# A change to a kernel

A Trainium2 kernel in raw Bass. Each change is traced through the code before it is run; then its result is given, and at the end why.

## The inputs

From the reference program:

~~~python
kernel_name = 'mk_conv_seq_d4_conv_nhwc256_r2_e030a0'
~~~

The reference program's inputs, by name, type and shape:

~~~text
x: float32 [4, 64, 128, 128]
L0_conv_w1: float32 [16, 64]
L0_conv_bn1_gamma: float32 [16]
L0_conv_bn1_beta: float32 [16]
L0_conv_bn1_mean: float32 [16]
L0_conv_bn1_var: float32 [16]
L0_conv_x_min: float32 [16, 4]
L0_conv_x_max: float32 [16, 4]
L0_conv_y_min: float32 [16, 4]
L0_conv_y_max: float32 [16, 4]
L0_conv_bn2_gamma: float32 [64]
L0_conv_bn2_beta: float32 [64]
L0_conv_bn2_mean: float32 [64]
L0_conv_bn2_var: float32 [64]
L1_conv_ln1_w: float32 [4, 64]
L1_conv_ln1_b: float32 [4, 64]
L1_conv_ln2_w: float32 [4, 64]
L1_conv_ln2_b: float32 [4, 64]
L1_conv_w1: float32 [4, 2, 64, 64]
L1_conv_w2: float32 [4, 2, 64, 64]
L1_conv_b1: float32 [4, 2, 64]
L1_conv_b2: float32 [4, 2, 64]
L1_conv_mlp_w1: float32 [4, 64, 256]
L1_conv_mlp_b1: float32 [4, 256]
L1_conv_mlp_w2: float32 [4, 256, 64]
L1_conv_mlp_b2: float32 [4, 64]
L2_conv_w1: float32 [16, 64]
L2_conv_bn1_gamma: float32 [16]
L2_conv_bn1_beta: float32 [16]
L2_conv_bn1_mean: float32 [16]
L2_conv_bn1_var: float32 [16]
L2_conv_x_min: float32 [16, 4]
L2_conv_x_max: float32 [16, 4]
L2_conv_y_min: float32 [16, 4]
L2_conv_y_max: float32 [16, 4]
L2_conv_bn2_gamma: float32 [64]
L2_conv_bn2_beta: float32 [64]
L2_conv_bn2_mean: float32 [64]
L2_conv_bn2_var: float32 [64]
L3_conv_w1: float32 [16, 64]
L3_conv_bn1_gamma: float32 [16]
L3_conv_bn1_beta: float32 [16]
L3_conv_bn1_mean: float32 [16]
L3_conv_bn1_var: float32 [16]
L3_conv_x_min: float32 [16, 4]
L3_conv_x_max: float32 [16, 4]
L3_conv_y_min: float32 [16, 4]
L3_conv_y_max: float32 [16, 4]
L3_conv_bn2_gamma: float32 [64]
L3_conv_bn2_beta: float32 [64]
L3_conv_bn2_mean: float32 [64]
L3_conv_bn2_var: float32 [64]
~~~

## The kernel

This version passes the check below. Parts that the changes do not touch are left out, as marked.

~~~python
from contextlib import ExitStack
import numpy as np
import concourse.bass as bass
from concourse import mybir
F32 = mybir.dt.float32
F16 = mybir.dt.float16
I32 = mybir.dt.int32
ALU = mybir.AluOpType
ACT = mybir.ActivationFunctionType
AX = mybir.AxisListType
P = 128
B, C = 4, 64
NB = 4
K = C // NB
HALF = P // 2
L = 4
HID = 256
HC = HID // P
KW = P // 2 + 1
THR = 0.01
BANK = 512
BN1_EPS, BN2_EPS, LN_EPS = 1e-5, 1e-3, 1e-5
DELTA, IDENT, DFT_W, COS, SIN, IDFT_W, CENTRE, N_CONST = range(8)
def constants():
    n = np.arange(P)
    out = np.zeros((N_CONST, P, P))
    out[DELTA] = n[None, :] - n[:, None]
    out[IDENT] = np.eye(P)
    turn = 2 * np.pi * (np.outer(n, n) % P) / P
    out[COS], out[SIN] = np.cos(turn), np.sin(turn)
    out[DFT_W][:, :KW] = np.cos(turn[:, :KW]) / P
    out[DFT_W][:, KW:] = -np.sin(turn[:, 1:KW - 1]) / P
    out[IDFT_W][:HALF] = 2 * np.cos(turn[:HALF]) / P
    out[IDFT_W][0] = 1 / P
    out[IDFT_W][HALF] = np.cos(turn[HALF]) / P
    out[IDFT_W][HALF + 1:] = -2 * np.sin(turn[1:HALF]) / P
    for h in range(2):
        out[CENTRE][h * C:(h + 1) * C, h * C:(h + 1) * C] = np.eye(C) - 1 / C
    return out.astype(np.float32)
def chain(eng, sem, count, ins):
# ... lines 41 to 48 stand in the diff
        def psum(name):
            return ctx.enter_context(nc.psum_tensor(f"{tag}_{name}", [P, BANK], F32))
# ... lines 51 to 312 stand in the diff
HB = 8
BLOCKS = P // HB
STRIP = 2
SH = HB * STRIP
STRIPS = BLOCKS // STRIP
LOADS = 4
AHEAD = 3 * STRIP
W_SCALE = 64.0
ROOT_STEPS = 14
RSQRT_GUESS = 0x5F3759DF
# ... lines 323 to 328 left out
def root_step(nc, dve, step, n, view, j):
    V = nc.vector
    total, total_sq, v, r, mean = (view(q) for q in range(5))
    if j:
        dve.wait_ge(step, n[0])
    if j == 0:
        V.tensor_scalar(mean, total, 1.0 / C, None, ALU.mult)
        ins = V.scalar_tensor_tensor(out=v, in0=total, scalar=-1.0 / (C * C), in1=total, op0=ALU.mult, op1=ALU.mult)
    elif j == 1:
        ins = V.scalar_tensor_tensor(out=v, in0=total_sq, scalar=1.0 / C, in1=v, op0=ALU.mult, op1=ALU.add)
    elif j == 2:
        ins = V.tensor_scalar(v, v, 0.0, LN_EPS, ALU.max, ALU.add)
    elif j == 3:
        ins = V.tensor_scalar(r.bitcast(I32), v.bitcast(I32), 1, None, ALU.logical_shift_right)
    elif j == 4:
        ins = V.tensor_scalar(r.bitcast(I32), r.bitcast(I32), -1.0, float(RSQRT_GUESS), ALU.mult, ALU.add)
    elif j % 3 == 2:
        ins = V.tensor_tensor(total, r, r, ALU.mult)
    elif j % 3 == 0:
        ins = V.scalar_tensor_tensor(out=total, in0=total, scalar=-0.5, in1=v, op0=ALU.mult, op1=ALU.mult)
    else:
        ins = V.scalar_tensor_tensor(out=r, in0=total, scalar=1.5, in1=r, op0=ALU.add, op1=ALU.mult)
    n[0] += 1
    return ins.then_inc(step, 1)
def inverse_std(nc, dve, step, n, view):
    for j in range(ROOT_STEPS):
        root_step(nc, dve, step, n, view, j)
    dve.wait_ge(step, n[0])
# ... lines 357 to 362 left out
def afno_layers(nc, const, w, src, dst):
    with ExitStack() as ctx:
        def sb(name, shape, dtype=F32):
            return ctx.enter_context(nc.sbuf_tensor(f"a_{name}", shape, dtype))
        def sem(name):
            s = ctx.enter_context(nc.semaphore(f"a_{name}"))
            sems.append(s)
            return s
        sems = []
        bank = [ctx.enter_context(nc.psum_tensor(f"a_bank{i}", [P, BANK], F32)) for i in range(8)]
# ... lines 373 to 377 left out
        hidden = m2_flat[:, 0:8 * BANK].rearrange("p (r i n) -> p r i n", r=2, i=4)
        delta = m2_flat[:, 8 * BANK:10 * BANK].rearrange("p (r n) -> p r n", r=2)
        sq = m2_flat[:, 10 * BANK:10 * BANK + 2 * C * SH].rearrange("p (k c h) -> p k c h", k=2, c=C)
# ... lines 381 to 388 left out
        xc = sb("xc", [P, 2, C, HB])
# ... lines 390 to 395 left out
        ident, dft_w, cos, sin, idft_w, centre = (sb(n, [P, P]) for n in
                                                  ("ident", "dft_w", "cos", "sin", "idft_w", "centre"))
# ... lines 398 to 408 left out
        s_const, s_w, s_store, s_sums = sem("const"), sem("w"), sem("store"), sem("sums")
        s_part = [sem(f"part{i}") for i in range(LOADS)]
        s_step = sem("step")
        s_sq, s_sq_read, s_y = [sem("sq0"), sem("sq1")], [sem("sq_read0"), sem("sq_read1")], sem("y")
        s_wscaled, s_wfold, s_wready = sem("wscaled"), sem("wfold"), sem("wready")
        s_zero = sem("zero")
        s_fw, s_g_dve, s_g_act = sem("fw"), sem("g_dve"), sem("g_act")
        s_fh, s_xf, s_mix1, s_o1, s_mix2, s_o2 = (sem(n) for n in ("fh", "xf", "mix1", "o1", "mix2", "o2"))
        s_mag, s_top, s_masked, s_m = sem("mag"), sem("top"), sem("masked"), sem("m")
        s_ih, s_iy = sem("ih"), [sem("iy_dve"), sem("iy_act")]
        s_iw, s_x = sem("iw"), sem("x")
        s_root, s_xc, s_high, s_low = sem("root"), sem("xc"), sem("high"), sem("low")
        s_y2, s_tr, s_yc, s_up, s_hid, s_down, s_delta, s_back, s_xb, s_res = (
            sem(n) for n in ("y2", "tr", "yc", "up", "hid", "down", "delta", "back", "xb", "res"))
        def four(a):
            return a.rearrange("p (a b) -> p a b", a=4)
        with nc.Block() as block:
            @block.sync
            def _(sp):
                for t, i in ((ident, IDENT), (dft_w, DFT_W), (cos, COS), (sin, SIN), (idft_w, IDFT_W), (centre, CENTRE)):
                    sp.dma_start(t[:], const[i]).then_inc(s_const, 16)
                sp.wait_ge(s_const, 16 * 6)
            @block.vector
            def _(dve):
                dve.wait_ge(s_const, 16 * 6)
                nc.vector.tensor_copy(ident16[:], ident[:])
                nc.vector.memset(down[:], 0.0).then_inc(s_zero, 1)
                dve.wait_ge(s_zero, 1)
# ... lines 437 to 439 left out
        with nc.Fori(0, B) as b:
# ... lines 441 to 443 left out
                def _(sp):
                    for i, cs in enumerate(parts):
                        sp.dma_start(x[:, cs, :], src[b][:, cs, :]).then_inc(s_part[i], 16)
                @block.scalar
                def _(act):
                    for i, cs in enumerate(parts):
                        act.wait_ge(s_part[i], 16)
                        nc.scalar.activation(y[:, cs, :], x[:, cs, :], ACT.Square).then_inc(s_sq[0], 1)
                @block.vector
                def _(dve):
                    n = [0]
                    V = nc.vector
                    for i, cs in enumerate(parts):
                        dve.wait_ge(s_part[i], 16)
                        V.tensor_reduce(sums[:, 0, :, i], x[:, cs, :].rearrange("p c h -> p h c"), AX.X, ALU.add)
                        dve.wait_ge(s_sq[0], i + 1)
                        V.tensor_reduce(sums[:, 1, :, i], y[:, cs, :].rearrange("p c h -> p h c"), AX.X, ALU.add
                                        ).then_inc(s_sums, 1)
                    dve.wait_ge(s_sums, LOADS)
                    chain(dve, s_step, n, V.tensor_reduce(whole[:, 0:2, :], sums[:], AX.X, ALU.add))
                    inverse_std(nc, dve, s_step, n, lambda q: whole[:, q, :])
                    V.tensor_tensor(y[:], x[:], whole[:, 3, None, :].broadcast_to([P, C, P]), ALU.mult)
# ... lines 466 to 468 left out
            with nc.Fori(0, L) as l:
                with nc.Block() as block:
                    @block.sync
                    def _(sp):
                        with nc.allow_non_contiguous_dma("small weights"):
                            loads = []
                            for t, n in ((mix1, "w1"), (mix2, "w2")):
                                for rows in range(2):
                                    for cols in range(2):
                                        loads.append((t[rows * C:(rows + 1) * C, cols * C:(cols + 1) * C],
                                                      w[n][l, (rows + cols) % 2]))
                            loads.append((mix1_b[:], w["b1"][l].rearrange("r (c a) -> (r c) a", a=1)))
                            loads.append((mix2_b[:].rearrange("p r c -> p (r c)"),
                                          w["b2"][l].rearrange("r c -> (r c)").partition_broadcast(P)))
                            for t, n in ((ln1, "ln1"), (ln2, "ln2")):
                                for i in range(2):
                                    loads.append((t[i * C:(i + 1) * C, 0:1],
                                                  w[n + "_w"][l].rearrange("(c a) -> c a", a=1)))
                                loads.append((t[0:C, 1:2], w[n + "_b"][l].rearrange("(c a) -> c a", a=1)))
                            for i in range(2):
                                loads.append((up[i * C:(i + 1) * C, :], w["mlp_w1"][l]))
                            loads.append((up_b[:, 0:HC], w["mlp_b1"][l].rearrange("(j p) -> p j", p=P)))
                            for i in range(2):
                                loads.append((down[:, i, :, i * C:(i + 1) * C],
                                              w["mlp_w2"][l].rearrange("(j p) c -> p j c", p=P)))
                            loads.append((down_b[:], w["mlp_b2"][l].partition_broadcast(P)))
                            assert len(loads) == N_WLOAD
                            for o, i in loads:
                                sp.dma_start(o, i).then_inc(s_w, 16)
# ... lines 498 to 682 left out
                    def _(act):
                        A = nc.scalar.activation
# ... lines 685 to 767 left out
                    def _(pe):
                        M = nc.tensor.matmul
# ... lines 770 to 783 left out
                        for i in range(N_CHUNK + 2):
                            if i < N_CHUNK:
# ... lines 786 to 797 left out
                                mm.then_inc(s_fh, 1)
# ... lines 799 to 809 left out
                            if 0 <= j < N_CHUNK:
# ... lines 811 to 816 left out
                                mm.then_inc(s_mix2, 1)
                        pe.wait_ge(s_m, N_CHUNK)
                        for i in range(GROUPS):
                            if i >= 2:
                                pe.wait_ge(s_iy[i % 2], i // 2)
                            for c in range(4):
                                to = bank[i % 2][:, c * P:(c + 1) * P]
                                M(to, m1[:, 4 * i + c, :], cos[:], start=True, stop=False)
                                mm = M(to, m2[:, 4 * i + c, :], sin[:], start=False, stop=True)
                            mm.then_inc(s_ih, 1)
                        pe.wait_ge(s_iy[0], GROUPS // 2)
                        pe.wait_ge(s_iy[1], GROUPS // 2)
                        def inverse(i):
                            if i >= 2:
                                pe.wait_ge(s_x, inverse_before(i) + 1)
                            M(bank[inverse_bank(i)][:], idft_w[:], iy[:, :, i * HB:(i + 1) * HB], start=True, stop=True
                              ).then_inc(s_iw, 1)
                        def turn(i):
# ... lines 835 to 837 left out
                            for h in range(HB):
                                mm = nc.tensor.transpose(bank[2][:].bitcast(F16)[:, h * P:(h + 1) * P],
                                                         y2s[:, i % 2, h].rearrange("p r c -> p (r c)"), ident16[:])
                            mm.then_inc(s_tr, 1)
                        def mlp_up(i):
                            pe.wait_ge(s_yc, i + 1)
                            for j in range(4):
                                if i >= 1:
                                    pe.wait_ge(s_hid, 4 * (i - 1) + j + 1)
                                for part in range(2):
                                    mm = M(bank[4 + j][:], up_w[:, part, j % HC * P:(j % HC + 1) * P],
                                           yc[:, i % 2, j // HC * BANK:(j // HC + 1) * BANK], start=part == 0,
                                           stop=part == 1)
                                mm.then_inc(s_up, 1)
                        def mlp_down(i):
# ... lines 853 to 855 left out
                            for j in range(4):
                                mm = M(bank[3][:], down[:, j // HC, j % HC, :], hidden[:, i % 2, j, :], start=j == 0,
                                       stop=j == 3)
                            mm.then_inc(s_down, 1)
                        def turn_back(i):
                            pe.wait_ge(s_delta, i + 1)
                            pe.wait_ge(s_x, AHEAD)
                            if i >= 1:
                                pe.wait_ge(s_res, i)
                            for k in range(HB // 2):
                                mm = nc.tensor.transpose(bank[1][:, k * P:(k + 1) * P],
                                                         delta[:, i % 2, k * P:(k + 1) * P], ident[:])
                            mm.then_inc(s_back, 1)
# ... lines 869 to 882 left out
                for q in sems:
                    nc.gpsimd.sem_clear(q)
                nc.all_engine_barrier()
            with nc.Block() as block:
                @block.sync
                def _(sp):
                    sp.dma_start(dst[b], x[:]).then_inc(s_store, 16)
                    sp.wait_ge(s_store, 16)
            nc.gpsimd.sem_clear(s_store)
            nc.all_engine_barrier()
LAYER_INPUTS = {
    "L0_conv": ["w1", "bn1_gamma", "bn1_beta", "bn1_mean", "bn1_var", "x_min", "x_max", "y_min", "y_max",
                "bn2_gamma", "bn2_beta", "bn2_mean", "bn2_var"],
    "L1_conv": ["ln1_w", "ln1_b", "ln2_w", "ln2_b", "w1", "w2", "b1", "b2", "mlp_w1", "mlp_b1", "mlp_w2", "mlp_b2"],
}
LAYER_INPUTS["L2_conv"] = LAYER_INPUTS["L3_conv"] = LAYER_INPUTS["L0_conv"]
def build(nc, ins, out):
    const = ins["constants"]
    part = {t: {n: ins[f"{t}_{n}"] for n in names} for t, names in LAYER_INPUTS.items()}
    def scratch(name, shape):
        return nc.dram_tensor(name, shape, F32, kind="Internal").ap()
    turned = [scratch(f"turned{i}", [B, P, C, P]) for i in range(3)]
    z = [scratch(f"z{i}", [B, K, P, P]) for i in range(3)]
    x = ins["x"]
    def edges(w, p, q):
# ... lines 908 to 921 stand in the diff
    nc = bacc.Bacc("TRN2", target_bir_lowering=False, num_devices=1)
    names = ["x"] + [f"{t}_{n}" for t, ns in LAYER_INPUTS.items() for n in ns]
    arrays = {n: np.ascontiguousarray(inputs[n]) for n in names}
    arrays["constants"] = constants()
    aps = {n: nc.dram_tensor(f"in_{n}", a.shape, mybir.dt.from_np(a.dtype), kind="ExternalInput").ap()
           for n, a in arrays.items()}
    out = nc.dram_tensor("out", (B, C, P, P), F32, kind="ExternalOutput").ap()
    build(nc, aps, out)
    r = run_bass_kernel_spmd(nc, [{f"in_{n}": a for n, a in arrays.items()}], core_ids=[0])
    return r.results[0]["out"]
~~~

## The check

Each version is built for the chip and then run in the instruction-level simulator with its race detector on. The run must end, and the outputs must be finite and agree with the reference within bounds. A version can fail by a data race, a semaphore race, a deadlock, NaN or inf, wrong values, a read of memory that it has not written, or a refusal by the build. The simulator fills memory that was never written with NaN and refuses most reads of bytes that still belong to an earlier tile.

## Change 1, to the kernel above

~~~diff
--- before.py
+++ after.py
@@ -41,8 +41,7 @@
     count[0] += 1
     ins.then_inc(sem, 1)
     eng.wait_ge(sem, count[0])
-def box_layer(nc, tag, const, w, turns, src, dst, zd, K_UNROLL=8):
-    CH8 = HALF * P // BANK
+def box_layer(nc, tag, const, w, turns, src, dst, zd, s_par, s_z_out):
     with ExitStack() as ctx:
         def sb(name, shape):
             return ctx.enter_context(nc.sbuf_tensor(f"{tag}_{name}", shape, F32))
@@ -51,262 +50,338 @@
         def sem(name):
             return ctx.enter_context(nc.semaphore(f"{tag}_{name}"))
         banks = [psum(f"bank{i}") for i in range(8)]
+        z_banks = (3, 4, 6, 7)
         delta, ident = sb("delta", [P, P]), sb("ident", [P, P])
         edges = sb("edges", [P, 2, 2, C])
         bn2 = sb("bn2", [P, 4, C])
-        scale2, bias2, t2 = sb("scale2", [P, C]), sb("bias2", [P, C]), sb("t2", [P, 3, C])
+        affine, t2 = sb("affine", [P, 2, C]), sb("t2", [P, 3, C])
+        scale2, bias2 = affine[:, 0, :], affine[:, 1, :]
         bn1r = sb("bn1r", [P, 2, K])
         bn1c = sb("bn1c", [2 * K, 4])
         inv1 = sb("inv1", [P, K])
         inv1c, bias1 = sb("inv1c", [2 * K, 1]), sb("bias1", [2 * K, 2])
         w1t = sb("w1t", [P, K])
         w1bd = sb("w1bd", [P, 2 * K])
-        s_par, s_step, s_sqrt, s_var, s_w1 = (sem(x) for x in ("par", "step", "sqrt", "var", "w1"))
-        s_act0 = sem("act0")
-        s_x = [sem("x0"), sem("x1")]
-        s_z_mm, s_z_dve, s_z_act = sem("z_mm"), sem("z_dve"), sem("z_act")
-        s_z_out = [sem("z_out0"), sem("z_out1")]
-        def bc(a):
-            return a.partition_broadcast(P)
-        with ExitStack() as zctx:
-            xc = zctx.enter_context(nc.sbuf_tensor(f"{tag}_xc", [P, 2, HALF * P], F32))
-            zs = zctx.enter_context(nc.sbuf_tensor(f"{tag}_zs", [2 * K, 2, HALF * P], F32))
-            with nc.Block() as block:
-                @block.sync
-                def _(sp):
-                    par = [(delta[:], const[DELTA]), (ident[:], const[IDENT])]
-                    for ax, (hi, lo) in enumerate((("p_max", "p_min"), ("q_max", "q_min"))):
-                        for m, n in enumerate((hi, lo)):
-                            par.append((edges[:, ax, m, :], bc(w[n].rearrange("k n -> (k n)"))))
-                    for i, n in enumerate(("bn2_gamma", "bn2_beta", "bn2_mean", "bn2_var")):
-                        par.append((bn2[:, i, :], bc(w[n])))
-                    for i, n in enumerate(("bn1_gamma", "bn1_var")):
-                        par.append((bn1r[:, i, :], bc(w[n])))
-                    for i, n in enumerate(("bn1_gamma", "bn1_beta", "bn1_mean", "bn1_var")):
-                        for h in range(2):
-                            par.append((bn1c[h * K:(h + 1) * K, i:i + 1], w[n].rearrange("(k a) -> k a", a=1)))
-                    for h in range(2):
-                        par.append((w1t[h * C:(h + 1) * C, :], w["w1"].rearrange("k c -> c k")))
-                    assert len(par) == N_PAR
-                    def load(b):
-                        if b >= 2:
-                            sp.wait_ge(s_z_mm, CH8 * (b - 1))
-                        for h in range(2):
-                            sp.dma_start(xc[h * C:(h + 1) * C, b % 2, :].rearrange("c (p q) -> c p q", q=P),
-                                         src["half"](b, h)).then_inc(s_x[b % 2], 16)
-                    with nc.allow_non_contiguous_dma("small parameters"):
-                        for i, (o, j) in enumerate(par):
-                            sp.dma_start(o, j).then_inc(s_par, 16)
-                            if i == 11:
-                                load(0)
-                    for b in range(1, B):
-                        load(b)
-                @block.vector
-                def _(dve):
-                    n = [0]
-                    V = nc.vector
-                    dve.wait_ge(s_par, 16 * N_PAR)
-                    V.tensor_scalar(t2[:, 0, :], bn2[:, 3, :], BN2_EPS, None, ALU.add)
-                    V.tensor_scalar(inv1[:], bn1r[:, 1, :], BN1_EPS, None, ALU.add)
-                    V.tensor_scalar(inv1c[:], bn1c[:, 3:4], BN1_EPS, None, ALU.add)
-                    V.memset(w1bd[:], 0.0).then_inc(s_var, 1)
-                    dve.wait_ge(s_sqrt, 3)
-                    V.reciprocal(t2[:, 0, :], t2[:, 0, :])
-                    V.reciprocal(inv1[:], inv1[:])
-                    chain(dve, s_step, n, V.reciprocal(inv1c[:], inv1c[:]))
-                    V.tensor_tensor(t2[:, 0, :], t2[:, 0, :], bn2[:, 0, :], ALU.mult)
-                    V.tensor_tensor(inv1[:], inv1[:], bn1r[:, 0, :], ALU.mult)
-                    chain(dve, s_step, n, V.tensor_tensor(inv1c[:], inv1c[:], bn1c[:, 0:1], ALU.mult))
-                    for h in range(2):
-                        V.tensor_tensor(w1bd[h * C:(h + 1) * C, h * K:(h + 1) * K], w1t[h * C:(h + 1) * C, :],
-                                        inv1[h * C:(h + 1) * C, :], ALU.mult).then_inc(s_w1, 1)
-                    chain(dve, s_step, n, V.tensor_tensor(bias1[:, 0:1], inv1c[:], bn1c[:, 2:3], ALU.mult))
-                    V.tensor_tensor(bias1[:, 1:2], bn1c[:, 1:2], bias1[:, 0:1], ALU.subtract).then_inc(s_w1, 1)
-                    V.tensor_tensor(bias2[:], t2[:, 0, :], bn2[:, 2, :], ALU.mult)
-                    V.tensor_tensor(t2[:, 1, :], edges[:, 0, 0, :], edges[:, 0, 1, :], ALU.subtract)
-                    chain(dve, s_step, n, V.tensor_tensor(t2[:, 2, :], edges[:, 1, 0, :], edges[:, 1, 1, :],
-                                                          ALU.subtract))
-                    V.tensor_tensor(bias2[:], bn2[:, 1, :], bias2[:], ALU.subtract)
-                    chain(dve, s_step, n, V.tensor_tensor(t2[:, 1, :], t2[:, 1, :], t2[:, 2, :], ALU.mult))
-                    chain(dve, s_step, n, V.reciprocal(t2[:, 2, :], t2[:, 1, :]))
-                    V.tensor_tensor(scale2[:], t2[:, 0, :], t2[:, 2, :], ALU.mult)
-                    dve.wait_ge(s_w1, 3)
-                    for b in range(B):
-                        for j in range(0, CH8, 2):
-                            t = b * CH8 + j
-                            dve.wait_ge(s_z_mm, t + 1)
-                            if b >= 2 and j == 0:
-                                dve.wait_ge(s_z_out[b % 2], 32)
-                            V.tensor_scalar(zs[:, b % 2, j * BANK:(j + 1) * BANK], banks[t % 4][0:2 * K, :],
-                                            bias1[:, 1:2], None, ALU.add).then_inc(s_z_dve, 1)
-                @block.scalar
-                def _(act):
-                    act.wait_ge(s_var, 1)
-                    for a in (t2[:, 0, :], inv1[:], inv1c[:]):
-                        nc.scalar.activation(a, a, ACT.Sqrt).then_inc(s_sqrt, 1)
-                    act.wait_ge(s_w1, 3)
-                    for b in range(B):
-                        for j in range(1, CH8, 2):
-                            t = b * CH8 + j
-                            act.wait_ge(s_z_mm, t + 1)
-                            if b >= 2 and j == 1:
-                                act.wait_ge(s_z_out[b % 2], 32)
-                            nc.scalar.activation(zs[:, b % 2, j * BANK:(j + 1) * BANK], banks[t % 4][0:2 * K, :],
-                                                 ACT.Identity, bias=bias1[:, 1:2]).then_inc(s_z_act, 1)
-                @block.tensor
-                def _(pe):
-                    pe.wait_ge(s_w1, 3)
-                    for b in range(B):
-                        pe.wait_ge(s_x[b % 2], 32 * (b // 2 + 1))
-                        for j in range(CH8):
-                            t = b * CH8 + j
-                            if t >= 4:
-                                pe.wait_ge((s_z_dve, s_z_act)[j % 2], t // 2 - 1)
-                            nc.tensor.matmul(banks[t % 4][0:2 * K, :], w1bd[:], xc[:, b % 2, j * BANK:(j + 1) * BANK],
-                                             start=True, stop=True).then_inc(s_z_mm, 1)
-                @block.gpsimd
-                def _(pool):
-                    for b in range(B):
-                        pool.wait_ge(s_z_dve, CH8 // 2 * (b + 1))
-                        pool.wait_ge(s_z_act, CH8 // 2 * (b + 1))
-                        for h in range(2):
-                            pool.dma_start(zd[b, :, h * HALF:(h + 1) * HALF, :].rearrange("k p q -> k (p q)"),
-                                           zs[h * K:(h + 1) * K, b % 2, :]).then_inc(s_z_out[b % 2], 16)
-                    for i in range(2):
-                        pool.wait_ge(s_z_out[i], 32 * B // 2)
-        STEPS = K_UNROLL * B
-        z = sb("z", [P, 2, B, P])
-        x = sb("x", [P, 2, B, NB, P])
-        raw = sb("raw", [P, 2, 4, NB, P])
-        taps = sb("taps", [P, 2, 2, NB, P])
+        xc = sb("xc", [P, 4, U_ROWS * P])
+        zs = sb("zs", [2 * K, 4, U_ROWS * P])
+        z = sb("z", [P, 3, B, P])
+        x = sb("x", [P, 3, B, NB, P])
+        raw = sb("raw", [P, 3, 4, NB, P])
+        taps = sb("taps", [P, 3, 2, NB, P])
+        affine_k = sb("affine_k", [P, 3, 2, NB])
         half1 = sb("half1", [P, 2, NB, P])
         pre = sb("pre", [P, 2, NB, P])
         summed = sb("summed", [P, 2, NB, P])
         o = sb("o", [P, 4, NB, P])
-        s_ld = [sem("ld0"), sem("ld1")]
-        s_raw, s_taps, s_clip = sem("raw"), sem("taps"), sem("clip")
+        s_par1, s_var1, s_sqrt1, s_w1, s_bias1 = (sem(x) for x in ("par1", "var1", "sqrt1", "w1", "bias1"))
+        s_par_c = sem("par_c")
+        s_step, s_sqrt, s_var = (sem(x) for x in ("step", "sqrt", "var"))
+        s_unit = [sem(f"unit{i}") for i in range(4)]
+        s_z_mm, s_z_dve, s_z_act = sem("z_mm"), sem("z_dve"), sem("z_act")
+        s_z_first = [sem(f"z_first{b}") for b in range(B)]
+        s_z_ld, s_x_ld = [sem(f"z_ld{i}") for i in range(3)], [sem(f"x_ld{i}") for i in range(3)]
+        s_raw, s_clip, s_taps, s_bn2 = sem("raw"), sem("clip"), sem("taps"), sem("bn2")
         s_f1, s_h1, s_f2, s_pre, s_sum, s_relu = (sem(n) for n in ("f1", "h1", "f2", "pre", "sum", "relu"))
         s_out = [sem(f"out{i}") for i in range(4)]
-        all_sems = s_ld + [s_raw, s_taps, s_clip, s_f1, s_h1, s_f2, s_pre, s_sum, s_relu] + s_out
-        with nc.Fori(0, K // K_UNROLL) as kk:
-            with nc.Block() as block:
-                @block.sync
-                def _(sp):
-                    def load(u):
-                        k = kk * K_UNROLL + u
-                        if u >= 2:
-                            sp.wait_ge(s_sum, B * (u - 1))
-                        sp.dma_start(z[:, u % 2], zd[:, k].rearrange("b p q -> p b q")).then_inc(s_ld[u % 2], 16)
-                        for b in range(B):
-                            sp.dma_start(x[:, u % 2, b], src["pcq"](b)[:, bass.ds(k * NB, NB), :]
-                                         ).then_inc(s_ld[u % 2], 16)
-                    load(0)
-                    for s in range(STEPS):
-                        u, b = divmod(s, B)
-                        if b == 0 and u + 1 < K_UNROLL:
-                            load(u + 1)
-                        k = kk * K_UNROLL + u
-                        sp.wait_ge(s_relu, s + 1)
-                        sp.dma_start(dst(b)[:, bass.ds(k * NB, NB), :], o[:, s % 4]).then_inc(s_out[s % 4], 16)
-                    for i in range(4):
-                        sp.wait_ge(s_out[i], 16 * (STEPS // 4))
-                @block.gpsimd
-                def _(pool):
-                    for u in range(K_UNROLL):
-                        k = kk * K_UNROLL + u
-                        if u >= 2:
-                            pool.wait_ge(s_taps, u - 1)
-                        e = edges[:].rearrange("p a m c -> p (a m) c")[:, :, bass.ds(k * NB, NB)]
-                        nc.gpsimd.tensor_tensor(raw[:, u % 2], delta[:, None, None, :].broadcast_to([P, 4, NB, P]),
-                                                e[:, :, :, None].broadcast_to([P, 4, NB, P]), ALU.add
-                                                ).then_inc(s_raw, 1)
-                @block.vector
-                def _(dve):
-                    n = [0]
-                    V = nc.vector
-                    def make_taps(u):
-                        k = kk * K_UNROLL + u
-                        dve.wait_ge(s_raw, u + 1)
-                        r = raw[:, u % 2].rearrange("p (a m) n i -> p a m (n i)", a=2)
-                        chain(dve, s_clip, n, V.tensor_scalar(raw[:, u % 2], raw[:, u % 2], 0.0, 1.0, ALU.max, ALU.min))
-                        if u >= 2:
-                            dve.wait_ge(s_f2, B * (u - 1))
-                        chain(dve, s_clip, n, V.tensor_tensor(taps[:, u % 2].rearrange("p a n i -> p a (n i)"),
-                                                              r[:, :, 0], r[:, :, 1], ALU.subtract))
-                        V.tensor_tensor(taps[:, u % 2, 1], taps[:, u % 2, 1],
-                                        scale2[:, bass.ds(k * NB, NB)][:, :, None].broadcast_to([P, NB, P]),
-                                        ALU.mult).then_inc(s_taps, 1)
-                    make_taps(0)
-                    for s in range(STEPS):
-                        u, b = divmod(s, B)
-                        k = kk * K_UNROLL + u
-                        if b == 0 and u + 1 < K_UNROLL:
-                            make_taps(u + 1)
-                        dve.wait_ge(s_f2, s + 1)
+        def bc(a):
+            return a.partition_broadcast(P)
+        def place(i, l):
+            return (l % 2, l // 2) if isinstance(i, int) and i == 0 and l < 2 * B else divmod(l, B)
+        def following(i, l):
+            return (i, l + 1) if l + 1 < GROUP_STEPS else (i + 1, 0)
+        def is_first_group(i):
+            return isinstance(i, int) and i == 0
+        def is_last_group(i):
+            return isinstance(i, int) and i == GROUPS_K - 1
+        def two_on(i, u):
+            return (i, u + 2) if u == 0 else (i + 1, u - 1)
+        def beyond(i, u):
+            return isinstance(i, int) and 3 * i + u >= K
+        def steps(i):
+            return B if is_last_group(i) else GROUP_STEPS
+        def run(eng, group):
+            group(0)
+            with eng.Fori(1, GROUPS_K - 2) as i:
+                group(i)
+            for i in range(GROUPS_K - 2, GROUPS_K):
+                group(i)
+        with nc.Block() as block:
+            @block.sync
+            def _(sp):
+                def load_unit(t):
+                    b, j = divmod(t, B)
+                    if t >= 4:
+                        sp.wait_ge(s_z_mm, U_CHUNKS * (t - 3))
+                    for h in range(2):
+                        sp.dma_start(xc[h * C:(h + 1) * C, t % 4, :].rearrange("c (p q) -> c p q", q=P),
+                                     src["half"](b, h)[:, j * U_ROWS:(j + 1) * U_ROWS, :]).then_inc(s_unit[t % 4], 16)
+                def load_x(k, u):
+                    for b in range(B):
+                        sp.dma_start(x[:, u, b], src["pcq"](b)[:, bass.ds(k * NB, NB), :]).then_inc(s_x_ld[u], 16)
+                def load_z(k, u):
+                    sp.dma_start(z[:, u], zd[:, k].rearrange("b p q -> p b q")).then_inc(s_z_ld[u], 16)
+                with nc.allow_non_contiguous_dma("small parameters"):
+                    for i, n in enumerate(("bn1_gamma", "bn1_var")):
+                        sp.dma_start(bn1r[:, i, :], bc(w[n])).then_inc(s_par1, 16)
+                    for h in range(2):
+                        sp.dma_start(w1t[h * C:(h + 1) * C, :], w["w1"].rearrange("k c -> c k")).then_inc(s_par1, 16)
+                    for t in range(UNITS):
+                        load_unit(t)
+                        if t in (7, 11):
+                            load_x(t // 4 - 1, t // 4 - 1)
+                    for b in range(B):
+                        for i in range(4):
+                            sp.wait_ge(s_z_out[i], 32 * (b + 1))
+                        sp.dma_start(z[:, 0:2, b, :], zd[b, 0:2].rearrange("k p q -> p k q")).then_inc(s_z_first[b], 16)
+                        if b == 1:
+                            load_x(2, 2)
+                    load_z(2, 2)
+                def group(i):
+                    for l in range(steps(i)):
+                        u, b = place(i, l)
+                        if is_first_group(i):
+                            if l in (2 * B - 1, 2 * B):
+                                sp.wait_ge(s_sum, l)
+                                load_z(l - 2 * B + 4, l - 2 * B + 1)
+                                load_x(l - 2 * B + 4, l - 2 * B + 1)
+                        elif b == 0 and not beyond(i, u + 2):
+                            sp.wait_ge(s_sum, i * GROUP_STEPS + l)
+                            load_z(i * 3 + u + 2, (u + 2) % 3)
+                            load_x(i * 3 + u + 2, (u + 2) % 3)
+                        sp.wait_ge(s_relu, i * GROUP_STEPS + l + 1)
+                        sp.dma_start(dst(b)[:, bass.ds((i * 3 + u) * NB, NB), :], o[:, l % 4]).then_inc(s_out[l % 4], 16)
+                run(sp, group)
+                for i in range(4):
+                    sp.wait_ge(s_out[i], 16 * (K * B // 4))
+            @block.gpsimd
+            def _(pool):
+                par = [(bn2[:, i, :], bc(w[n])) for i, n in enumerate(("bn2_gamma", "bn2_beta", "bn2_mean", "bn2_var"))]
+                for ax, names in enumerate((("p_max", "p_min"), ("q_max", "q_min"))):
+                    for m, n in enumerate(names):
+                        par.append((edges[:, ax, m, :], bc(w[n].rearrange("k n -> (k n)"))))
+                par += [(delta[:], const[DELTA]), (ident[:], const[IDENT])]
+                assert len(par) == N_PAR
+                for a, d in par:
+                    pool.dma_start(a, d).then_inc(s_par, 16)
+                def store_unit(t):
+                    b, j = divmod(t, B)
+                    pool.wait_ge(s_z_dve, U_CHUNKS // 2 * (t + 1))
+                    pool.wait_ge(s_z_act, U_CHUNKS // 2 * (t + 1))
+                    for h in range(2):
+                        rows = h * HALF + j * U_ROWS
+                        pool.dma_start(zd[b, :, rows:rows + U_ROWS, :].rearrange("k p q -> k (p q)"),
+                                       zs[h * K:(h + 1) * K, t % 4, :]).then_inc(s_z_out[t % 4], 16)
+                def make_raw(i, u):
+                    if not is_first_group(i):
+                        pool.wait_ge(s_taps, i * 3 + u - 2)
+                    e = edges[:].rearrange("p a m c -> p (a m) c")[:, :, bass.ds((i * 3 + u) * NB, NB)]
+                    nc.gpsimd.tensor_tensor(raw[:, u], delta[:, None, None, :].broadcast_to([P, 4, NB, P]),
+                                            e[:, :, :, None].broadcast_to([P, 4, NB, P]), ALU.add).then_inc(s_raw, 1)
+                def group(i):
+                    if is_first_group(i):
+                        for t in range(UNITS):
+                            store_unit(t)
+                            if 2 <= t < 5:
+                                if t == 2:
+                                    pool.wait_ge(s_par, 16 * N_PAR)
+                                make_raw(0, t - 2)
+                    else:
+                        for u in range(steps(i) // B):
+                            make_raw(i, u)
+                run(pool, group)
+                for i in range(4):
+                    pool.wait_ge(s_z_out[i], 32 * UNITS // 4)
+            @block.vector
+            def _(dve):
+                n = [0]
+                V = nc.vector
+                def make_taps(i, u, part):
+                    k = i * 3 + u
+                    r = raw[:, u].rearrange("p (a m) n i -> p a m (n i)", a=2)
+                    if part == 0:
+                        dve.wait_ge(s_raw, k + 1)
+                        V.tensor_scalar(raw[:, u], raw[:, u], 0.0, 1.0, ALU.max, ALU.min).then_inc(s_clip, 1)
+                    elif part == 1:
+                        dve.wait_ge(s_clip, k + 1)
+                        if not is_first_group(i):
+                            first_slot = isinstance(i, int) and (i, u) == (1, 0)
+                            dve.wait_ge(s_f2, 2 * B if first_slot else i * GROUP_STEPS + (u - 2) * B)
+                        V.tensor_copy(affine_k[:, u], affine[:, :, bass.ds(k * NB, NB)])
+                        V.tensor_tensor(taps[:, u].rearrange("p a n i -> p a (n i)"), r[:, :, 0], r[:, :, 1],
+                                        ALU.subtract).then_inc(s_taps, 1)
+                dve.wait_ge(s_par1, 16 * 4)
+                V.memset(w1bd[:], 0.0)
+                V.tensor_scalar(inv1[:], bn1r[:, 1, :], BN1_EPS, None, ALU.add).then_inc(s_var1, 1)
+                dve.wait_ge(s_sqrt1, 1)
+                chain(dve, s_step, n, V.reciprocal(inv1[:], inv1[:]))
+                chain(dve, s_step, n, V.tensor_tensor(inv1[:], inv1[:], bn1r[:, 0, :], ALU.mult))
+                for h in range(2):
+                    V.tensor_tensor(w1bd[h * C:(h + 1) * C, h * K:(h + 1) * K], w1t[h * C:(h + 1) * C, :],
+                                    inv1[h * C:(h + 1) * C, :], ALU.mult).then_inc(s_w1, 1)
+                dve.wait_ge(s_par_c, 16 * 8)
+                V.tensor_scalar(inv1c[:], bn1c[:, 0:1], BN1_EPS, None, ALU.add).then_inc(s_var, 1)
+                dve.wait_ge(s_sqrt, 1)
+                chain(dve, s_step, n, V.reciprocal(inv1c[:], inv1c[:]))
+                chain(dve, s_step, n, V.tensor_tensor(inv1c[:], inv1c[:], bn1c[:, 1:2], ALU.mult))
+                chain(dve, s_step, n, V.tensor_tensor(bias1[:, 0:1], inv1c[:], bn1c[:, 2:3], ALU.mult))
+                V.tensor_tensor(bias1[:, 1:2], bn1c[:, 3:4], bias1[:, 0:1], ALU.subtract).then_inc(s_bias1, 1)
+                def second_bn():
+                    dve.wait_ge(s_par, 16 * N_PAR)
+                    V.tensor_scalar(t2[:, 0, :], bn2[:, 3, :], BN2_EPS, None, ALU.add).then_inc(s_var, 1)
+                    dve.wait_ge(s_sqrt, 2)
+                    chain(dve, s_step, n, V.reciprocal(t2[:, 0, :], t2[:, 0, :]))
+                    chain(dve, s_step, n, V.tensor_tensor(t2[:, 0, :], t2[:, 0, :], bn2[:, 0, :], ALU.mult))
+                    V.tensor_tensor(bias2, t2[:, 0, :], bn2[:, 2, :], ALU.mult)
+                    V.tensor_tensor(t2[:, 1, :], edges[:, 0, 0, :], edges[:, 0, 1, :], ALU.subtract)
+                    chain(dve, s_step, n, V.tensor_tensor(t2[:, 2, :], edges[:, 1, 0, :], edges[:, 1, 1, :],
+                                                          ALU.subtract))
+                    V.tensor_tensor(bias2, bn2[:, 1, :], bias2, ALU.subtract)
+                    chain(dve, s_step, n, V.tensor_tensor(t2[:, 1, :], t2[:, 1, :], t2[:, 2, :], ALU.mult))
+                    chain(dve, s_step, n, V.reciprocal(t2[:, 2, :], t2[:, 1, :]))
+                    V.tensor_tensor(scale2, t2[:, 0, :], t2[:, 2, :], ALU.mult).then_inc(s_bn2, 1)
+                    dve.wait_ge(s_bn2, 1)
+                dve.wait_ge(s_bias1, 1)
+                for c in range(0, UNITS * U_CHUNKS, 2):
+                    t, j = divmod(c, U_CHUNKS)
+                    dve.wait_ge(s_z_mm, c + 1)
+                    if t >= 4 and j == 0:
+                        dve.wait_ge(s_z_out[t % 4], 32 * (t // 4))
+                    V.tensor_scalar(zs[:, t % 4, j * BANK:(j + 1) * BANK], banks[z_banks[c % 4]][0:2 * K, :],
+                                    bias1[:, 1:2], None, ALU.add).then_inc(s_z_dve, 1)
+                    if c == 4 * U_CHUNKS + 2:
+                        second_bn()
+                    if j == 0 and 5 <= t < 5 + 4:
+                        make_taps(0, *divmod(t - 5, 2))
+                def relu(i, l):
+                    s = i * GROUP_STEPS + l
+                    dve.wait_ge(s_sum, s + 1)
+                    if not is_first_group(i) or l >= 4:
+                        dve.wait_ge(s_out[l % 4], 16 * (i * 3 + l // 4))
+                    V.tensor_scalar(o[:, l % 4], summed[:, l % 2], 0.0, None, ALU.max).then_inc(s_relu, 1)
+                def group(i):
+                    for l in range(steps(i)):
+                        u, b = place(i, l)
+                        s = i * GROUP_STEPS + l
                         if not turns and b == 0:
-                            dve.wait_ge(s_ld[u % 2], 16 * (B + 1) * (u // 2 + 1))
-                        V.tensor_tensor(pre[:, s % 2], banks[2 + s % 2].rearrange("p (n i) -> p n i", n=NB),
-                                        bias2[:, bass.ds(k * NB, NB)][:, :, None].broadcast_to([P, NB, P]),
-                                        ALU.add).then_inc(s_pre, 1)
+                            dve.wait_ge(s_x_ld[u], 16 * B * (i + 1))
                         dve.wait_ge(s_pre, s + 1)
-                        if s >= 2:
-                            dve.wait_ge(s_relu, s - 1)
-                        res = (banks[4 + s % 2].rearrange("p (n i) -> p n i", n=NB) if turns
-                               else x[:, u % 2, b])
-                        V.scalar_tensor_tensor(out=summed[:, s % 2], in0=pre[:, s % 2], scalar=0.0, in1=res,
-                                               op0=ALU.max, op1=ALU.add).then_inc(s_sum, 1)
-                @block.scalar
-                def _(act):
-                    def relu(s):
-                        act.wait_ge(s_sum, s + 1)
-                        if s >= 4:
-                            act.wait_ge(s_out[s % 4], 16 * (s // 4))
-                        nc.scalar.activation(o[:, s % 4], summed[:, s % 2], ACT.Relu).then_inc(s_relu, 1)
-                    for s in range(STEPS):
+                        res = (banks[5 + l % 3].rearrange("p (n i) -> p n i", n=NB) if turns else x[:, u, b])
+                        V.tensor_tensor(summed[:, l % 2], pre[:, l % 2], res, ALU.add).then_inc(s_sum, 1)
+                        if is_first_group(i) and l < 2 * B:
+                            if l < 2:
+                                make_taps(0, 2, l)
+                            elif l >= 2 * B - 2:
+                                make_taps(1, 0, l % 2)
+                        elif b < 2 and not beyond(i, u + 2):
+                            make_taps(*two_on(i, u), b)
+                        relu(i, l)
+                run(dve, group)
+            @block.scalar
+            def _(act):
+                with nc.allow_non_contiguous_dma("small parameters"):
+                    for i, n in enumerate(("bn1_var", "bn1_gamma", "bn1_mean", "bn1_beta")):
+                        for h in range(2):
+                            act.dma_start(bn1c[h * K:(h + 1) * K, i:i + 1], w[n].rearrange("(k a) -> k a", a=1)
+                                          ).then_inc(s_par_c, 16)
+                act.wait_ge(s_var1, 1)
+                nc.scalar.activation(inv1[:], inv1[:], ACT.Sqrt).then_inc(s_sqrt1, 1)
+                act.wait_ge(s_var, 1)
+                nc.scalar.activation(inv1c[:], inv1c[:], ACT.Sqrt).then_inc(s_sqrt, 1)
+                act.wait_ge(s_bias1, 1)
+                for c in range(1, UNITS * U_CHUNKS, 2):
+                    t, j = divmod(c, U_CHUNKS)
+                    act.wait_ge(s_z_mm, c + 1)
+                    if t >= 4 and j == 1:
+                        act.wait_ge(s_z_out[t % 4], 32 * (t // 4))
+                    nc.scalar.activation(zs[:, t % 4, j * BANK:(j + 1) * BANK], banks[z_banks[c % 4]][0:2 * K, :],
+                                         ACT.Identity, bias=bias1[:, 1:2]).then_inc(s_z_act, 1)
+                    if c == 4 * U_CHUNKS + 1:
+                        act.wait_ge(s_var, 2)
+                        nc.scalar.activation(t2[:, 0, :], t2[:, 0, :], ACT.Sqrt).then_inc(s_sqrt, 1)
+                def second_bn(i, l):
+                    u, b = place(i, l)
+                    s = i * GROUP_STEPS + l
+                    act.wait_ge(s_f2, s + 1)
+                    if not is_first_group(i) or l >= 2:
+                        act.wait_ge(s_sum, s - 1)
+                    for n in range(NB):
+                        ins = nc.scalar.activation(pre[:, l % 2, n], banks[2 + l % 3][:, n * P:(n + 1) * P], ACT.Relu,
+                                                   bias=affine_k[:, u, 1, n:n + 1], scale=affine_k[:, u, 0, n:n + 1])
+                    ins.then_inc(s_pre, 1)
+                def group(i):
+                    for l in range(steps(i)):
+                        s = i * GROUP_STEPS + l
                         act.wait_ge(s_f1, s + 1)
-                        if s >= 2:
+                        if not is_first_group(i) or l >= 2:
                             act.wait_ge(s_f2, s - 1)
-                        nc.scalar.activation(half1[:, s % 2], banks[s % 2].rearrange("p (n i) -> p n i", n=NB),
+                        nc.scalar.activation(half1[:, l % 2], banks[l % 2].rearrange("p (n i) -> p n i", n=NB),
                                              ACT.Copy).then_inc(s_h1, 1)
-                        if s >= 1:
-                            relu(s - 1)
-                    relu(STEPS - 1)
-                @block.tensor
-                def _(pe):
-                    def first(s):
-                        u, b = divmod(s, B)
-                        if b == 0:
-                            pe.wait_ge(s_ld[u % 2], 16 * (B + 1) * (u // 2 + 1))
-                            pe.wait_ge(s_taps, u + 1)
-                        if s >= 2:
-                            pe.wait_ge(s_h1, s - 1)
-                        nc.tensor.matmul(banks[s % 2][:], z[:, u % 2, b, :],
-                                         taps[:, u % 2, 0].rearrange("p n i -> p (n i)"),
-                                         start=True, stop=True).then_inc(s_f1, 1)
-                    def second(s):
-                        u, b = divmod(s, B)
-                        if s >= 2:
-                            pe.wait_ge(s_sum, s - 1)
-                        if turns:
-                            for j in range(NB):
-                                nc.tensor.transpose(banks[4 + s % 2][:, j * P:(j + 1) * P], x[:, u % 2, b, j, :],
-                                                    ident[:])
-                        pe.wait_ge(s_h1, s + 1)
+                        if l:
+                            second_bn(i, l - 1)
+                        elif not is_first_group(i):
+                            second_bn(i - 1, GROUP_STEPS - 1)
+                run(act, group)
+                second_bn(GROUPS_K - 1, B - 1)
+            @block.tensor
+            def _(pe):
+                pe.wait_ge(s_w1, 2)
+                for c in range(UNITS * U_CHUNKS):
+                    t, j = divmod(c, U_CHUNKS)
+                    if j == 0:
+                        pe.wait_ge(s_unit[t % 4], 32 * (t // 4 + 1))
+                    if c >= 4:
+                        pe.wait_ge((s_z_dve, s_z_act)[c % 2], c // 2 - 1)
+                    nc.tensor.matmul(banks[z_banks[c % 4]][0:2 * K, :], w1bd[:], xc[:, t % 4, j * BANK:(j + 1) * BANK],
+                                     start=True, stop=True).then_inc(s_z_mm, 1)
+                def first(i, l):
+                    u, b = place(i, l)
+                    if is_first_group(i) and u < 2:
+                        pe.wait_ge(s_z_first[b], 16)
+                    elif b == 0:
+                        pe.wait_ge(s_z_ld[u], 16 * (i + (u == 2)))
+                    if b == 0:
+                        pe.wait_ge(s_x_ld[u], 16 * B * (i + 1))
+                        pe.wait_ge(s_taps, i * 3 + u + 1)
+                    if not is_first_group(i) or l >= 2:
+                        pe.wait_ge(s_h1, i * GROUP_STEPS + l - 1)
+                    nc.tensor.matmul(banks[l % 2][:], z[:, u, b, :], taps[:, u, 0].rearrange("p n i -> p (n i)"),
+                                     start=True, stop=True).then_inc(s_f1, 1)
+                def second(i, l):
+                    u, b = place(i, l)
+                    if is_first_group(i) and l == 1:
+                        pe.wait_ge(s_z_dve, UNITS * U_CHUNKS // 2)
+                        pe.wait_ge(s_z_act, UNITS * U_CHUNKS // 2)
+                    if not is_first_group(i) or l >= 3:
+                        pe.wait_ge(s_sum, i * GROUP_STEPS + l - 2)
+                    if turns:
                         for j in range(NB):
-                            h, t = half1[:, s % 2, j, :], taps[:, u % 2, 1, j, :]
-                            mm = nc.tensor.matmul(banks[2 + s % 2][:, j * P:(j + 1) * P], t if turns else h,
-                                                  h if turns else t, start=True, stop=True)
-                        mm.then_inc(s_f2, 1)
-                    first(0)
-                    for s in range(STEPS):
-                        if s + 1 < STEPS:
-                            first(s + 1)
-                        second(s)
-            for q in all_sems:
-                nc.gpsimd.sem_clear(q)
-            nc.all_engine_barrier()
+                            nc.tensor.transpose(banks[5 + l % 3][:, j * P:(j + 1) * P], x[:, u, b, j, :], ident[:])
+                    pe.wait_ge(s_h1, i * GROUP_STEPS + l + 1)
+                    for j in range(NB):
+                        h, t = half1[:, l % 2, j, :], taps[:, u, 1, j, :]
+                        mm = nc.tensor.matmul(banks[2 + l % 3][:, j * P:(j + 1) * P], t if turns else h,
+                                              h if turns else t, start=True, stop=True)
+                    mm.then_inc(s_f2, 1)
+                def group(i):
+                    for l in range(steps(i)):
+                        if l + 1 < steps(i) or not is_last_group(i):
+                            first(*following(i, l))
+                        second(i, l)
+                pe.wait_ge(s_par, 16 * N_PAR)
+                first(0, 0)
+                run(pe, group)
+        for q in ([s_par1, s_par_c, s_var1, s_sqrt1, s_w1, s_bias1, s_par, s_step, s_sqrt, s_var, s_z_mm, s_z_dve, s_z_act]
+                  + s_unit + s_z_out + s_z_first + s_z_ld + s_x_ld
+                  + [s_raw, s_clip, s_taps, s_bn2, s_f1, s_h1, s_f2, s_pre, s_sum, s_relu] + s_out):
+            nc.gpsimd.sem_clear(q)
+        nc.all_engine_barrier()
+UNITS = 4 * B
+U_ROWS = HALF // 4
+U_CHUNKS = U_ROWS * P // BANK
+GROUPS_K = (K + 2) // 3
+GROUP_STEPS = 3 * B
 PAIRS = 10
-N_PAR = 2 + 4 + 4 + 2 + 8 + 2
+N_PAR = 4 + 4 + 2
 N_CHUNK = 17
 N_WLOAD = 22
 GROUPS = C // 4
@@ -908,14 +983,16 @@
         return w | {"p_max": w[p + "_max"], "p_min": w[p + "_min"], "q_max": w[q + "_max"], "q_min": w[q + "_min"]}
     def from_turned(t):
         return {"pcq": lambda b: t[b], "half": lambda b, h: t[b, h * HALF:(h + 1) * HALF].rearrange("w c h -> c w h")}
-    box_layer(nc, "L0", const, edges(part["L0_conv"], "x", "y"), True,
-              {"pcq": lambda b: x[b].rearrange("c h w -> h c w"), "half": lambda b, h: x[b, :, h * HALF:(h + 1) * HALF]},
-              lambda b: turned[0][b], z[0])
-    afno_layers(nc, const, part["L1_conv"], turned[0], turned[1])
-    box_layer(nc, "L2", const, edges(part["L2_conv"], "y", "x"), False, from_turned(turned[1]),
-              lambda b: turned[2][b], z[1])
-    box_layer(nc, "L3", const, edges(part["L3_conv"], "y", "x"), True, from_turned(turned[2]),
-              lambda b: out[b].rearrange("c h w -> h c w"), z[2])
+    with nc.semaphore("par") as s_par, ExitStack() as ctx:
+        s_z_out = [ctx.enter_context(nc.semaphore(f"z_out{i}")) for i in range(4)]
+        box_layer(nc, "L0", const, edges(part["L0_conv"], "x", "y"), True,
+                  {"pcq": lambda b: x[b].rearrange("c h w -> h c w"), "half": lambda b, h: x[b, :, h * HALF:(h + 1) * HALF]},
+                  lambda b: turned[0][b], z[0], s_par, s_z_out)
+        afno_layers(nc, const, part["L1_conv"], turned[0], turned[1])
+        box_layer(nc, "L2", const, edges(part["L2_conv"], "y", "x"), False, from_turned(turned[1]),
+                  lambda b: turned[2][b], z[1], s_par, s_z_out)
+        box_layer(nc, "L3", const, edges(part["L3_conv"], "y", "x"), True, from_turned(turned[2]),
+                  lambda b: out[b].rearrange("c h w -> h c w"), z[2], s_par, s_z_out)
 def kernel(**inputs):
     import concourse.bacc as bacc
     from concourse.bass_utils import run_bass_kernel_spmd
~~~

### Trace

1. The diff, in order.
 - `box_layer` takes `s_par` and `s_z_out` from outside.
 - `xc` and `zs` become 4 slots of 16 rows. `z`, `x`, `raw`, `taps` and the new `affine_k` have 3 slots each.
 - `z_banks = (3, 4, 6, 7)`. The first product uses banks 0 and 1, the second 2+l%3, the transposes 5+l%3.
 - `scale2` and `bias2` become halves of `affine`; the `bn1c` columns are reordered.
 - The three phases merge into one block. `run` unrolls group 0, loops 1..3, then unrolls 4 and 5.
 - BN2 and its relu move to ScalarE; the final relu moves to VectorE.
 - `N_PAR` is 10, and there are new constants. `build` makes the five shared semaphores.

2. Constants: UNITS=16, U_ROWS=16, U_CHUNKS=16*128/512=4, GROUPS_K=6, GROUP_STEPS=12. Steps are 5*12+4=64=K*B. 12 divides by 2, 3 and 4, so `l%2`, `l%3` and `l%4` continue across groups. `par` has 4+4+2=10 entries, which matches. Main buffers in KiB: 32+32+6+24+24+12+4+4+4+8=150 per partition, with small tiles beside them. That is well below 208.

3. Setup. `s_par1` gets 4 DMAs and the wait is 64. `s_par_c` gets 8 and the wait is 128. The columns are now var, gamma, mean, beta. The code adds EPS to column 0, multiplies by 1, then by 2, and subtracts from 3. This is the right affine. The `w1bd` memset is followed by two `chain` waits before the partial writes. `pe.wait_ge(s_w1, 2)` meets the two increments. The removed third `s_w1` increment is replaced by `s_bias1`, on which both evacuating engines wait.

4. Unit loads. t=4 waits `s_z_mm` 4, so unit 0 has been consumed; t=15 waits 48, so unit 11 has. `s_unit[t%4]` is waited at 32*(t//4+1), and a later load of that slot cannot be issued before that wait has passed.
 PSUM reuse: c=4 waits `s_z_dve` 1 and c=5 waits `s_z_act` 1. c=63 waits `s_z_act` 30, which is c=59. Each is exactly the previous user of the bank.

5. Can the z stores be mistaken for each other? `zs` slot 0 at t=4 waits `s_z_out[0]` 32 on both VectorE and ScalarE. Store 4 then follows `s_z_dve` 10 and `s_z_act` 10. So two units never fill one semaphore together, and sync's `32 * (b + 1)` on all four means that b's whole z has landed. The Trainium skill's page "DMA: Bandwidth & Descriptors" warns of sharing a semaphore between DMAs in flight. Here only the two halves of one unit share it, and the full 32 is waited.

6. Does `second_bn` deadlock in the z loop? ScalarE stops after c=17 for `s_var` 2. VectorE at c=18 needs `s_z_mm` 19. PE c=18 needs `s_z_dve` 8, while VectorE has done c=0..16, giving 9. So VectorE arrives, raises `s_var` to 2, and ScalarE raises `s_sqrt` to 2. The parameters come from gpsimd's own earlier DMAs. Closed. The dependent operations inside are chained, and the last is waited through `s_bn2` before `affine` is copied at t=6.

7. Raw and taps. Pool makes raw 0, 1, 2 after stores 2, 3, 4. VectorE handles taps 0 at t=5,6 and taps 1 at t=7,8 (c=20..32, all after c=18). Taps 2 comes at l=0,1. PE needs `s_taps` 3 in first(0,8), issued before second(0,7), so it is already there. Later raw k waits `s_taps` k-2, so taps k-3 has read the slot.

8. The interleaved group 0 is the suspect: `place(0,l)` is (l%2, l//2) for l<8. Slot 0 is last used at l=6 and slot 1 at l=7.
 - Taps k=3 is made at l=6,7. The general count would be 12-8=4, too small, but `first_slot` gives 8. VectorE already passed `s_pre` 8, so f2 is 8: no deadlock.
 - Taps k=4 at l=8,9 waits 12-4=8, correct for slot 1.
 - Taps k=5 at steps 12,13 waits 12, correct for slot 2.
 - Sync at l=7 waits `s_sum` 7 and loads k=3 into slot 0; at l=8 it waits 8 and loads k=4 into slot 1. Step 12 waits 12 and loads k=5 into slot 2.
 All three counts fit.

9. `affine_k` has no explicit wait against ScalarE's reads. Slot 0 is rewritten at l=7, after VectorE waited `s_pre` 8; its last read is step 6. Slot 2 is rewritten at step 13 after `s_pre` 14; its last read is step 11. In the other direction, ScalarE waits `s_f2`, PE waited `s_taps` before that, and the copy precedes the increment on VectorE. The page "PSUM — Partial Sum Buffer" says VectorE's queue is strict FIFO. Numerically, relu(scale*conv+bias) with `[P,1]` pointers equals the old scaled taps plus bias, clamped.

10. PSUM handover. Step 0 writes banks 2 and 5, neither in `z_banks`. Step 1 writes 3 and 6, after `s_z_dve` and `s_z_act` reach 32. Step 2 (4 and 7) follows on the same queue. Step 3 waits `s_sum` 1, after which bank 2 (ScalarE) and bank 5 (VectorE) have both been read. First at s waits `s_h1` s-1, which frees its bank. At every point the engines use different banks.

11. Loads per slot: first(1,0) waits `s_z_ld[0]` 16 and `s_x_ld[0]` 128. First(0,8) waits `s_z_ld[2]` 16. First(1,8) waits `s_z_ld[2]` 32. For slots 0 and 1, each b of group 0 waits its own `s_z_first[b]`. Group 4: u=0 loads 14, u=1 loads 15, and u=2 is `beyond`. Group 5 uses 15, slot 0, count 16*5: loads 3, 6, 9, 12, 15 are five. `s_x_ld[0]` is 64*6: k=0,3,...,15 are six.

12. Steady flow at step s: PE issues first(s+1), then second(s). ScalarE does half1(s), then BN(s-1). `pre[s%2]` waits `s_sum` s-1, so sum s-2 is done. Half1 waits `s_f2` s-1. VectorE waits its own `s_sum` before the relu, and `o[l%4]` waits 16*(3i+l//4); s=12 gives 48, three stores. Sync at step s needs at most `s_sum` s and `s_relu` s+1, and of sync's stores VectorE needs only store s-4. No cycle. ScalarE's BN of step 12i-1 comes through `second_bn(i - 1, 11)`, place (2,3), right for i=1 too. The last one is `second_bn(5, 3)`.

13. End. Each output slot gets 16 stores, and sync waits 256. All DMA semaphores are waited in full by some engine before the block ends, then cleared and followed by a barrier, so the shared ones start from 0 in L2 and L3. The implementation of `eng.Fori` and of waits with register values is not printed.

14. Weighing: no fault was found. The riskiest access is the rewriting of `taps` and `affine_k` slot 0 for k=3 under the interleaved order. It is closed by `dve.wait_ge(s_f2, 2 * B if first_slot else ...)` and by `dve.wait_ge(s_pre, s + 1)`. The remaining risk is the per-engine loop with computed waits. The forecast is a pass.

Verdict before the run: it passes the check (chance of passing: 87 in 100).

### Result

The version failed with a semaphore race.

~~~text
SemaphoreRace: Pool (I-7315) drains, which waits for semaphore $100 par to reach 320, the software DGE's count for the DMAs it queued on it, but the semaphore is at 160 after being decremented or cleared without a dma_reset: on hardware Pool is still waiting (dma_reset the semaphore before clearing it).
~~~

## Trying a fix

The message says that Pool's software DGE expects `par` to stand at 320, while the semaphore is at 160. Only gpsimd increments `s_par`: 10 entries of `par` times 16 give 160 a layer, so 320 is the total of L0 and L2. The change creates `s_par` once in `build`, yet `nc.gpsimd.sem_clear(q)` sets it to 0 after L0. L2 raises it to 160 again, but the software count has continued. Step 13 took the clear and barrier for a full restart. `s_z_out` has the same slip: each of its four semaphores gains 128 a layer and is cleared. A repair can keep semaphore and software count equal. Leaving these five uncleared and offsetting every wait by the earlier layers does that, keeps the sharing, and uses only printed calls, unlike `dma_reset`, whose form is not printed.

~~~diff
--- before.py
+++ after.py
@@ -42,5 +42,7 @@
     ins.then_inc(sem, 1)
     eng.wait_ge(sem, count[0])
-def box_layer(nc, tag, const, w, turns, src, dst, zd, s_par, s_z_out):
+def box_layer(nc, tag, const, w, turns, src, dst, zd, s_par, s_z_out, earlier):
+    par_done = 16 * N_PAR * (earlier + 1)
+    z_past = 32 * UNITS // 4 * earlier
     with ExitStack() as ctx:
         def sb(name, shape):
@@ -132,5 +134,5 @@
                     for b in range(B):
                         for i in range(4):
-                            sp.wait_ge(s_z_out[i], 32 * (b + 1))
+                            sp.wait_ge(s_z_out[i], z_past + 32 * (b + 1))
                         sp.dma_start(z[:, 0:2, b, :], zd[b, 0:2].rearrange("k p q -> p k q")).then_inc(s_z_first[b], 16)
                         if b == 1:
@@ -184,5 +186,5 @@
                             if 2 <= t < 5:
                                 if t == 2:
-                                    pool.wait_ge(s_par, 16 * N_PAR)
+                                    pool.wait_ge(s_par, par_done)
                                 make_raw(0, t - 2)
                     else:
@@ -191,5 +193,5 @@
                 run(pool, group)
                 for i in range(4):
-                    pool.wait_ge(s_z_out[i], 32 * UNITS // 4)
+                    pool.wait_ge(s_z_out[i], z_past + 32 * UNITS // 4)
             @block.vector
             def _(dve):
@@ -227,5 +229,5 @@
                 V.tensor_tensor(bias1[:, 1:2], bn1c[:, 3:4], bias1[:, 0:1], ALU.subtract).then_inc(s_bias1, 1)
                 def second_bn():
-                    dve.wait_ge(s_par, 16 * N_PAR)
+                    dve.wait_ge(s_par, par_done)
                     V.tensor_scalar(t2[:, 0, :], bn2[:, 3, :], BN2_EPS, None, ALU.add).then_inc(s_var, 1)
                     dve.wait_ge(s_sqrt, 2)
@@ -246,5 +248,5 @@
                     dve.wait_ge(s_z_mm, c + 1)
                     if t >= 4 and j == 0:
-                        dve.wait_ge(s_z_out[t % 4], 32 * (t // 4))
+                        dve.wait_ge(s_z_out[t % 4], z_past + 32 * (t // 4))
                     V.tensor_scalar(zs[:, t % 4, j * BANK:(j + 1) * BANK], banks[z_banks[c % 4]][0:2 * K, :],
                                     bias1[:, 1:2], None, ALU.add).then_inc(s_z_dve, 1)
@@ -293,5 +295,5 @@
                     act.wait_ge(s_z_mm, c + 1)
                     if t >= 4 and j == 1:
-                        act.wait_ge(s_z_out[t % 4], 32 * (t // 4))
+                        act.wait_ge(s_z_out[t % 4], z_past + 32 * (t // 4))
                     nc.scalar.activation(zs[:, t % 4, j * BANK:(j + 1) * BANK], banks[z_banks[c % 4]][0:2 * K, :],
                                          ACT.Identity, bias=bias1[:, 1:2]).then_inc(s_z_act, 1)
@@ -368,9 +370,9 @@
                             first(*following(i, l))
                         second(i, l)
-                pe.wait_ge(s_par, 16 * N_PAR)
+                pe.wait_ge(s_par, par_done)
                 first(0, 0)
                 run(pe, group)
-        for q in ([s_par1, s_par_c, s_var1, s_sqrt1, s_w1, s_bias1, s_par, s_step, s_sqrt, s_var, s_z_mm, s_z_dve, s_z_act]
-                  + s_unit + s_z_out + s_z_first + s_z_ld + s_x_ld
+        for q in ([s_par1, s_par_c, s_var1, s_sqrt1, s_w1, s_bias1, s_step, s_sqrt, s_var, s_z_mm, s_z_dve, s_z_act]
+                  + s_unit + s_z_first + s_z_ld + s_x_ld
                   + [s_raw, s_clip, s_taps, s_bn2, s_f1, s_h1, s_f2, s_pre, s_sum, s_relu] + s_out):
             nc.gpsimd.sem_clear(q)
@@ -988,10 +990,10 @@
         box_layer(nc, "L0", const, edges(part["L0_conv"], "x", "y"), True,
                   {"pcq": lambda b: x[b].rearrange("c h w -> h c w"), "half": lambda b, h: x[b, :, h * HALF:(h + 1) * HALF]},
-                  lambda b: turned[0][b], z[0], s_par, s_z_out)
+                  lambda b: turned[0][b], z[0], s_par, s_z_out, 0)
         afno_layers(nc, const, part["L1_conv"], turned[0], turned[1])
         box_layer(nc, "L2", const, edges(part["L2_conv"], "y", "x"), False, from_turned(turned[1]),
-                  lambda b: turned[2][b], z[1], s_par, s_z_out)
+                  lambda b: turned[2][b], z[1], s_par, s_z_out, 1)
         box_layer(nc, "L3", const, edges(part["L3_conv"], "y", "x"), True, from_turned(turned[2]),
-                  lambda b: out[b].rearrange("c h w -> h c w"), z[2], s_par, s_z_out)
+                  lambda b: out[b].rearrange("c h w -> h c w"), z[2], s_par, s_z_out, 2)
 def kernel(**inputs):
     import concourse.bacc as bacc
~~~

After the patch `par` stands at 160, 320 and 480 after the three layers, and each `s_z_out` at 128, 256 and 384, the sums of what Pool queued. Every printed wait on the five carries its offset, so none passes on an earlier layer's count. Memory is unchanged. The new risk is a missed offset or a limit on counts; `s_w` already reaches 352. L2 got through its parameter phase, though a later fault may have been hidden. Chance of passing: 85 in 100.

The patched version passed the check.

The run confirms that the build and the simulator accept the patched version in all three layers; it was not run on a chip. The patch cures the fault: the five semaphores keep the totals that Pool queued. No overlap is given up, only the restart from zero, so `earlier` must follow the order of the calls. The `s_z_out` hunks were not tested apart from those for `s_par`, so the need for them is not proven.

## Why change 1 failed

The rule comes from the message: a semaphore on which the software DGE has queued DMAs may not be cleared without a dma_reset if that DGE uses it again. Before the change, both semaphores were made in each `box_layer`. Only `z_out` was fed by Pool DMAs, and the printed clear list left it out, so no printed line of `box_layer` broke the rule. The message says that on hardware Pool would still be waiting, which is a hang (not run). That claim rests on the message alone.

The trace in hindsight. Step 13 went wrong: "then cleared and followed by a barrier, so the shared ones start from 0 in L2 and L3." It assumed that a semaphore value of 0 is the whole state. It did not ask which DGE feeds each cleared semaphore, or whether that DGE keeps a count of its own. Having all DMAs waited in full, which the step checked, does not help against that count.

The printed diff showed the change of pattern. In the old `box_layer`, Pool DMAs incremented only `s_z_out`, while `s_par` was fed from `sp`, and `all_sems` left both out. So no printed line there cleared a semaphore fed by Pool DMAs. The change moved `s_par` to Pool, shared both across layers and put both in the clear list.

Step 1 noted that the five semaphores come from outside and are shared, but not that they are now cleared or that `s_par` moves to Pool. The counts recomputed from steps 2, 4, 8 and 11 hold, but they concern one layer only.

To carry over. When a change shares semaphores across phases or moves DMAs to the Pool queue, list every semaphore that is both cleared and incremented by Pool DMAs. If Pool queues DMAs on it again after the clear, either do a dma_reset before the clear, as the message says, or keep it uncleared and offset the waits.
